# A change to a kernel

A Trainium2 kernel in Tile for eight cores. Each change is traced through the code before it is run; then its result is given, and at the end why.

## The kernel

This version passes the check below.

~~~python
import numpy as np
import ml_dtypes
import concourse.bass as bass
from concourse import mybir
BF = mybir.dt.bfloat16
F32 = mybir.dt.float32
ACT = mybir.ActivationFunctionType
ALU = mybir.AluOpType
ALL8 = ("core_a", "core_b", "hbm")
INV_FREQ = (
    "0000803fe5cf933fd5b0aa3f501cc53fa99ee33ff46c034096c4174044422f40c2624a4021b6694061f1864061d49b4000f3b340"
    "58cdcf4055f7ef40e68d0a4100002041dfc338410a5d5541646376412a438e413148a441bcb5bd41d612db4172fbfc41d5111242"
    "b9ad284279c94242c0ef604257e0814295fa95426031ad420000c842d6f4e642265a05431efe1943f4d331433e5a4d432b236d43"
    "c5eb8843271d9e434a96b64327d9d243d87bf343d8950c446d5822443b793b44b77d584400007a4406599044b0b0a644a67dc044"
    "f148de4467580045fb351445b7262b4571a44545dc3b6445b8c78345672d98454ebbaf4588eeca458957ea45934e0746"
)
def input_shard_spec():
    return {"L0_attn_x": (ALL8, None, None)}
def host_constants():
    inv = np.frombuffer(bytes.fromhex(INV_FREQ), dtype="<f4")
    pos = np.arange(512, dtype=np.float32)
    ang = (pos[:, None] * inv[None, :]).astype(np.float32).astype(np.float64)
    sin, cos = np.sin(ang).T, np.cos(ang).T
    c = np.concatenate([cos, cos], 0)
    s = np.concatenate([-sin, sin], 0)
    ident = np.eye(128)
    perm = np.roll(np.eye(128), 64, axis=1)
    return np.concatenate([ident, perm, np.fliplr(ident), c, s], 1).astype(ml_dtypes.bfloat16)
ENG = mybir.EngineType
def nat(t):
    return t.rearrange("d (h p c) -> d h c p", h=2, p=128)
def hcp(t):
    return t.rearrange("d (h c) p -> d h c p", h=2)
def kernel(tc, ins, outs):
    nc = tc.nc
    x = ins["L0_attn_x"]
    out = outs[0]
    w_in = ins["L0_attn_w"]
    const = nc.inline_tensor(host_constants(), name="host_consts")
    wext = nc.dram_tensor("wext", [1024], BF)
    sqd = nc.dram_tensor("sqd", [8, 512], BF)
    eps = 1e-5
    inv_s = float(1.0 / np.sqrt(128.0))
    with (
        tc.sbuf_pool(name="w", bufs=1) as wp,
        tc.sbuf_pool(name="a", bufs=1) as ap,
        tc.sbuf_pool(name="h", bufs=8) as hp,
        tc.psum_pool(name="pacc", bufs=1) as pacc,
    ):
        pools = {}
        def sb(shape, dt=BF, name=None, pool=ap):
            return pool.tile(shape, dt, name=name)
        def ps(shape, dt=F32, name=None):
            return pools["now"].tile(shape, dt, name=name, tag="w")
        with tc.manual_schedule(engines={ENG.PE, ENG.Activation, ENG.DVE, ENG.Pool, ENG.SP}):
            x_sb = sb([128, 4, 128], name="x_sb")
            nc.sync.dma_start(
                out=x_sb[:].rearrange("p (h c) d -> p h (c d)", h=2),
                in_=x[0].rearrange("(h p c) d -> p h (c d)", h=2, p=128),
            )
            wr = wp.tile([128, 8], BF, name="wr")
            nc.scalar.dma_start(out=wr[:], in_=ins["L0_ffn_W_router"][:, :])
            cols = wp.tile([128, 11], BF, name="cols")
            nc.scalar.dma_start(out=cols[:, 9:10], in_=ins["L0_attn_ln_w"][:].unsqueeze(1))
            nc.scalar.dma_start(out=cols[:, 10:11], in_=ins["L0_attn_ln_b"][:].unsqueeze(1))
            nc.scalar.preload_act_table(ACT.Silu)
            cst = wp.tile([128, 1408], BF, name="cst")
            nc.sync.dma_start(out=cst[:, 0:384], in_=const[:, 0:384])
            ident, perm, flip = cst[:, 0:128], cst[:, 128:256], cst[:, 256:384]
            uvw = wp.tile([128, 5, 128], BF, name="uvw")
            nc.sync.dma_start(out=uvw[:], in_=ins["L0_attn_uv_w"][:, :].rearrange("(c p) h -> p c h", p=128))
            nc.sync.dma_start(out=cols[:, 0:5].unsqueeze(2), in_=bass.AP(ins["L0_attn_uv_b"], 0, [[1, 128], [128, 5], [1, 1]]), allow_slow_non_contiguous=True)
            nc.sync.dma_start(out=cols[:, 5:7].unsqueeze(2), in_=bass.AP(ins["L0_attn_gamma"], 0, [[1, 128], [128, 2], [1, 1]]), allow_slow_non_contiguous=True)
            nc.sync.dma_start(out=cols[:, 7:9].unsqueeze(2), in_=bass.AP(ins["L0_attn_beta"], 0, [[1, 128], [128, 2], [1, 1]]), allow_slow_non_contiguous=True)
            nc.gpsimd.dma_start(out=wext[0:448].unsqueeze(1), in_=bass.AP(w_in, 126, [[0, 448], [1, 1]]))
            nc.sync.dma_start(out=bass.AP(wext, 448, [[127, 2], [1, 127], [1, 1]]), in_=bass.AP(w_in, 126, [[0, 2], [-1, 127], [1, 1]]), allow_slow_non_contiguous=True)
            nc.gpsimd.dma_start(out=wext[702:1024].unsqueeze(1), in_=bass.AP(w_in, 0, [[0, 322], [1, 1]]))
            vb = wp.tile([1, 256], BF, name="vb")
            nc.gpsimd.dma_start(out=vb[:], in_=ins["L0_attn_uv_b"][256:512].unsqueeze(0))
            wup = wp.tile([128, 9, 512], BF, name="wup")
            wdn = wp.tile([128, 9, 4, 128], BF, name="wdn")
            nc.sync.dma_start(out=cst[:, 384:1408], in_=const[:, 384:1408])
            nc.sync.dma_start(out=wup[:, 8, :], in_=ins["L0_ffn_W_sh_up"][:, :])
            nc.sync.dma_start(out=wdn[:, 8], in_=ins["L0_ffn_W_sh_down"][:, :].rearrange("(p c) d -> p c d", c=4))
            toep = wp.tile([128, 896], BF, name="toep")
            nc.sync.dma_start(out=toep[:], in_=bass.AP(wext, 0, [[1, 128], [1, 896]]))
            for g in range(4):
                es = slice(2 * g, 2 * g + 2)
                nc.sync.dma_start(out=wup[:, es, :], in_=ins["L0_ffn_W_up"][es, :, :].rearrange("e d h -> d e h"))
                nc.sync.dma_start(out=wdn[:, es], in_=ins["L0_ffn_W_down"][es, :, :].rearrange("e (p c) d -> p e c d", c=4))
            ow = wp.tile([128, 256], BF, name="ow")
            ob = wp.tile([1, 128], BF, name="ob")
            ones = wp.tile([128, 256], BF, name="ones")
            nc.vector.memset(ones[:], 1.0)
            nones = wp.tile([128, 128], BF, name="nones")
            nc.vector.memset(nones[:], -1.0 / 128.0)
            mhalf = wp.tile([128, 4], F32, name="mhalf")
            nc.vector.memset(mhalf[:], -0.5)
            phalf = wp.tile([128, 4, 2], F32, name="phalf")
            nc.vector.memset(phalf[:], 0.5)
            accs = [pacc.tile([128, 2, 128], F32, name=f"acc{h}") for h in range(2)]
            def warm(n):
                for _ in range(n):
                    nc.tensor.matmul(accs[1][:], lhsT=ones[:, 0:128], rhs=ones[:], start=True, stop=True)
            early = tc.psum_pool(name="pe", bufs=6)
            pools["now"] = early.__enter__()
            warm(11)
            pxT = ps([128, 4, 128], BF, "pxT")
            for k in range(4):
                nc.tensor.transpose(pxT[:, k, :], x_sb[:, k, :], ident)
            pcm = ps([128, 8], F32, "pcm")
            nc.tensor.matmul(pcm[:], lhsT=nones[:], rhs=wr[:], start=True, stop=True)
            warm(4)
            xT = sb([128, 4, 128], name="xT")
            nc.scalar.copy(xT[:], pxT[:])
            puvb = ps([128, 2, 128], BF, "puvb")
            nc.tensor.transpose(puvb[:, 0, :], uvw[:, 4, :], ident)
            nc.tensor.transpose(puvb[:, 1, :], uvw[:, 4, :], perm)
            puv = ps([128, 4, 128], BF, "puv")
            for k in range(4):
                nc.tensor.transpose(puv[:, k, :], uvw[:, k, :], ident)
            uvT = wp.tile([128, 6, 128], BF, name="uvT")
            nc.scalar.copy(uvT[:, 4:6, :], puvb[:])
            st = sb([128, 4, 6], F32, "st")
            mv = sb([128, 4, 2], F32, "mv")
            rr = sb([128, 2, 4], F32, "rr")
            rst = sb([128, 2, 4], F32, "rst")
            vec = wp.tile([128, 2, 11], F32, name="vec")
            cm = sb([128, 2, 8], name="cm", pool=wp)
            def stats(k):
                nc.vector.bn_stats(out=st[:, k, :], in_=x_sb[:, k, :])
            def aggr(k):
                nc.vector.bn_aggr(out=mv[:, k, :], in_=st[:, k, :])
            def var2(h):
                hs = slice(2 * h, 2 * h + 2)
                nc.vector.tensor_scalar(out=rr[:, 1, hs], in0=mv[:, hs, 1], scalar1=1.0 + eps, scalar2=eps * eps, op0=ALU.mult, op1=ALU.add)
                nc.gpsimd.tensor_tensor(out=rst[:, 1, hs], in0=rr[:, 1, hs], in1=mhalf[:, hs], op=ALU.pow)
            stats(0)
            stats(1)
            stats(2)
            aggr(0)
            aggr(1)
            stats(3)
            var2(0)
            aggr(2)
            aggr(3)
            nc.vector.tensor_copy(cm[:, 0, :], pcm[:])
            var2(1)
            nc.vector.tensor_scalar(out=rr[:, 0, :], in0=mv[:, :, 1], scalar1=eps, scalar2=None, op0=ALU.add)
            nc.gpsimd.tensor_tensor(out=rst[:, 0, :], in0=rr[:, 0, :], in1=mhalf[:], op=ALU.pow)
            nc.vector.tensor_tensor(out=cm[:, 1, :], in0=pcm[:], in1=cm[:, 0, :], op=ALU.subtract)
            nc.gpsimd.dma_start(out=ob[:], in_=ins["L0_attn_o_b"][:].unsqueeze(0))
            nc.gpsimd.dma_start(out=ow[:], in_=ins["L0_attn_o_w"][:, :])
            x2 = sb([128, 4, 128], name="x2")
            px2 = [ps([128, 2, 128], BF, f"px2{h}") for h in range(2)]
            x2T = sb([128, 512], name="x2T")
            def x2_half(h):
                for k in (2 * h, 2 * h + 1):
                    nc.vector.tensor_scalar(out=x2[:, k, :], in0=x_sb[:, k, :], scalar1=mv[:, k, 0:1], scalar2=rst[:, 1, k : k + 1], op0=ALU.subtract, op1=ALU.mult)
                    nc.tensor.transpose(px2[h][:, k - 2 * h, :], x2[:, k, :], ident)
            def x2T_half(h, eng):
                o = nat(x2T[:])[:, h]
                i = px2[h][:]
                if eng is nc.scalar:
                    nc.scalar.activation(o, i, ACT.Identity, bias=vec[:, 0, 10:11], scale=vec[:, 0, 9:10])
                else:
                    nc.vector.tensor_scalar(out=o, in0=i, scalar1=vec[:, 0, 9:10], scalar2=vec[:, 0, 10:11], op0=ALU.mult, op1=ALU.add)
            x2_half(0)
            nc.vector.tensor_copy(vec[:, 0, 9:11], cols[:, 9:11])
            x2T_half(0, nc.scalar)
            nc.scalar.copy(uvT[:, 0:4, :], puv[:])
            warm(1)
            pr = ps([128, 48], F32, "pr")
            for k in range(4):
                for j, r in enumerate((wr[:], cm[:, 0, :], cm[:, 1, :])):
                    nc.tensor.matmul(pr[:, 8 * k : 8 * k + 8], lhsT=xT[:, k, :], rhs=r, start=j == 0, stop=j == 2)
            lg = sb([128, 4, 8], F32, "lg")
            x2_half(1)
            nc.vector.tensor_copy(lg[:], pr[:, 0:32].rearrange("p (k e) -> p k e", k=4))
            warm(8)
            top = sb([128, 4, 8], F32, "top")
            for k in range(2):
                nc.vector.max(out=top[:, k, :], in_=lg[:, k, :])
            x2T_half(1, nc.vector)
            for k in range(2, 4):
                nc.vector.max(out=top[:, k, :], in_=lg[:, k, :])
            nc.vector.tensor_copy(vec[:, 0, 0:9], cols[:, 0:9])
            nc.tensor.matmul(pr[:, 32:41], lhsT=perm, rhs=cols[:, 0:9], start=True, stop=True)
            pba = [ps([128, 512], F32, f"pba{k}") for k in range(2)]
            nb = sb([128, 2, 512], name="nb")
            for k in range(2):
                nc.tensor.matmul(pba[k][:], lhsT=uvT[:, 4 + k, :], rhs=x2T[:], start=True, stop=True)
            tl = sb([128, 4, 2], F32, "tl")
            nc.vector.tensor_tensor(out=tl[:], in0=top[:, :, 0:2], in1=rst[:, 0, :].unsqueeze(2).to_broadcast([128, 4, 2]), op=ALU.mult)
            th = sb([128, 4, 2], F32, "th")
            nc.scalar.activation(th[:], tl[:], ACT.Tanh, scale=0.5)
            nc.vector.tensor_copy(vec[:, 1, 0:9], pr[:, 32:41])
            nc.scalar.activation(nb[:, 0, :], pba[0][:], ACT.Silu, bias=vec[:, 0, 4:5])
            nc.scalar.activation(nb[:, 1, :], pba[1][:], ACT.Silu, bias=vec[:, 1, 4:5])
            gb = sb([128, 2, 4], F32, "gb", wp)
            nc.vector.tensor_copy(gb[:], vec[:, :, 5:9])
            uT = sb([128, 2, 512], name="uT")
            pus = []
            for k in range(2):
                pu = ps([128, 512], F32, "pu")
                nc.tensor.matmul(pu[:], lhsT=uvT[:, k, :], rhs=x2T[:], start=True, stop=True)
                pus.append(pu)
            v = sb([128, 4, 256], name="v")
            def mm_v(g):
                pv = ps([128, 2, 256], F32, "pv")
                nc.tensor.matmul(pv[:], lhsT=ones[0:1, 0:128], rhs=vb[:].unsqueeze(1).to_broadcast([1, 2, 256]), start=True, stop=False)
                for k in range(2):
                    nc.tensor.matmul(pv[:, k, :], lhsT=x2T[:, bass.ts(2 * g + k, 128)], rhs=uvT[:, 2:4, :], start=False, stop=k == 1)
                return pv
            def act_v(g, pv):
                nc.scalar.activation(v[:, 2 * g : 2 * g + 2, :], pv[:], ACT.Silu)
            pv0 = mm_v(0)
            warm(4)
            xn = sb([128, 4, 128], name="xn")
            def norm(k):
                nc.vector.tensor_scalar(out=xn[:, k, :], in0=x_sb[:, k, :], scalar1=mv[:, k, 0:1], scalar2=rst[:, 0, k : k + 1], op0=ALU.subtract, op1=ALU.mult)
            pb = sb([128, 4, 2], F32, "pb")
            psm = sb([128, 4], F32, "psm")
            pi = sb([128, 4], F32, "pi")
            cw = sb([128, 4, 2], F32, "cw")
            norm(0)
            nc.vector.tensor_scalar(out=pb[:], in0=th[:], scalar1=0.5, scalar2=0.5, op0=ALU.mult, op1=ALU.add)
            norm(1)
            nc.vector.scalar_tensor_tensor(out=psm[:], in0=pb[:, :, 0], scalar=1e-6, in1=pb[:, :, 1], op0=ALU.add, op1=ALU.add)
            norm(2)
            nc.vector.reciprocal(pi[:], psm[:])
            norm(3)
            nc.vector.tensor_tensor(out=cw[:], in0=pb[:], in1=pi[:].unsqueeze(2).to_broadcast([128, 4, 2]), op=ALU.mult)
            nc.vector.tensor_scalar(out=gb[:, :, 0:4:2], in0=vec[:, :, 5:9:2], scalar1=inv_s, scalar2=None, op0=ALU.mult)
            ra = [sb([128, 2, 512], name=f"rope{j}") for j in range(2)]
            qk = sb([128, 2, 512], name="qk")
            def rope_ts(j, k):
                nc.vector.tensor_scalar(out=ra[j][:, k, :], in0=nb[:, k, :], scalar1=gb[:, k, j : j + 1], scalar2=gb[:, k, 2 + j : 3 + j], op0=ALU.mult, op1=ALU.add)
            rope_ts(0, 0)
            sq = sb([128, 4, 2], F32, "sq")
            nc.gpsimd.tensor_tensor(out=sq[:], in0=cw[:], in1=phalf[:], op=ALU.pow)
            resid = sb([128, 4, 128], F32, "resid")
            nc.gpsimd.tensor_tensor(out=resid[:], in0=x_sb[:], in1=xn[:], op=ALU.add)
            rope_t = cst[:, 384:1408].rearrange("p (k n) -> p k n", k=2)
            rope_ts(1, 0)
            rope_ts(0, 1)
            rope_ts(1, 1)
            m0 = sb([128, 4, 8], F32, "m0")
            m1 = sb([128, 4, 8], F32, "m1")
            nc.vector.tensor_tensor(out=m0[:], in0=lg[:], in1=top[:, :, 0:1].to_broadcast([128, 4, 8]), op=ALU.is_equal)
            nc.vector.tensor_tensor(out=m1[:], in0=lg[:], in1=top[:, :, 1:2].to_broadcast([128, 4, 8]), op=ALU.is_equal)
            nc.vector.tensor_tensor(out=ra[0][:], in0=ra[0][:], in1=rope_t, op=ALU.mult)
            nc.vector.tensor_tensor(out=m0[:], in0=m0[:], in1=sq[:, :, 0:1].to_broadcast([128, 4, 8]), op=ALU.mult)
            nc.vector.tensor_tensor(out=m1[:], in0=m1[:], in1=sq[:, :, 1:2].to_broadcast([128, 4, 8]), op=ALU.mult)
            sc = sb([128, 4, 8], name="sc")
            nc.vector.tensor_tensor(out=sc[:], in0=m0[:], in1=m1[:], op=ALU.add)
            nc.vector.tensor_tensor(out=qk[:, 0, :], in0=ra[0][:, 0, :], in1=ra[0][:, 1, :], op=ALU.add)
            nc.vector.tensor_tensor(out=ra[1][:], in0=ra[1][:], in1=rope_t, op=ALU.mult)
            nc.vector.tensor_tensor(out=qk[:, 1, :], in0=ra[1][:, 0, :], in1=ra[1][:, 1, :], op=ALU.add)
            pxn = ps([128, 4, 128], BF, "pxn")
            for k in range(4):
                nc.tensor.transpose(pxn[:, k, :], xn[:, k, :], ident)
            pv1 = mm_v(1)
            warm(4)
            xnT = sb([128, 512], name="xnT")
            nc.scalar.activation(uT[:, 0, :], pus[0][:], ACT.Silu, bias=vec[:, 0, 0:1])
            nc.scalar.copy(nat(xnT[:]), hcp(pxn[:]))
            nc.scalar.activation(uT[:, 1, :], pus[1][:], ACT.Silu, bias=vec[:, 0, 1:2])
            act_v(0, pv0)
            def open_acc(h):
                nc.tensor.matmul(accs[h][:], lhsT=ones[0:1, 0:128], rhs=ob[:].unsqueeze(1).to_broadcast([1, 2, 128]), start=True, stop=False)
            def down(hh, e, h, last):
                for cs in ((0, 1), (2, 3)):
                    for t in range(2):
                        for c in cs:
                            nc.tensor.matmul(accs[h][:, t, :], lhsT=hh[:, c, t:256:2], rhs=wdn[:, e, c, :], start=False, stop=last and t == 1 and c == 3)
            hsh = [sb([128, 4, 256], name=f"hsh{h}") for h in range(2)]
            def shared(h, g):
                p = ps([128, 2, 256], F32, "psh")
                for c in range(2):
                    nc.tensor.matmul(p[:, c, :], lhsT=wup[:, 8, 2 * g + c : 512 : 4], rhs=xnT[:, 256 * h : 256 * h + 256], start=True, stop=True)
                r = hp.tile([128, 2, 256], BF, name="rs", tag="r")
                nc.scalar.activation(r[:], p[:], ACT.Relu)
                nc.vector.tensor_tensor(out=hsh[h][:, 2 * g : 2 * g + 2, :], in0=r[:], in1=r[:], op=ALU.mult)
            shared(0, 0)
            warm(5)
            psc = ps([8, 4, 128], BF, "psc")
            for k in range(4):
                nc.tensor.transpose(psc[:, k, :], sc[:, k, :], ident)
            scT = sb([8, 512], name="scT")
            nc.scalar.copy(nat(scT[:]), hcp(psc[:]))
            nc.sync.dma_start(out=sqd[:, :], in_=scT[:])
            scb = sb([128, 8, 512], name="scb")
            for e0, e1 in ((2, 4), (4, 8)):
                nc.sync.dma_start(out=scb[:, e0:e1, :], in_=bass.AP(sqd, 512 * e0, [[0, 128], [512, e1 - e0], [1, 512]]))
            act_v(1, pv1)
            shared(0, 1)
            warm(3)
            xe = sb([128, 8, 512], name="xe")
            for e in range(2):
                p = ps([128, 512], F32, "pbc")
                nc.tensor.matmul(p[:], lhsT=ident[0:8, e : e + 1].to_broadcast([8, 128]), rhs=scT[:], start=True, stop=True)
                nc.vector.tensor_tensor(out=xe[:, e, :], in0=xnT[:], in1=p[:], op=ALU.mult)
            shared(1, 0)
            open_acc(0)
            shared(1, 1)
            kT = sb([128, 4, 512], name="kT")
            for c in range(4):
                if c < 2:
                    warm(1)
                if c == 2:
                    open_acc(1)
                    down(hsh[0], 8, 0, False)
                if c == 3:
                    down(hsh[1], 8, 1, False)
                pq = ps([128, 512], F32, "pq")
                nc.tensor.matmul(pq[:], lhsT=flip, rhs=toep[:, 384 - 128 * c : 896 - 128 * c], start=True, stop=False)
                nc.tensor.matmul(pq[:], lhsT=qk[:, 1, bass.ts(c, 128)], rhs=qk[:, 0, :], start=False, stop=True)
                r = hp.tile([128, 512], BF, name="rk", tag="r")
                nc.scalar.activation(r[:], pq[:], ACT.Relu)
                nc.vector.tensor_tensor(out=kT[:, c, :], in0=r[:], in1=r[:], op=ALU.mult)
            early.__exit__(None, None, None)
            late = tc.psum_pool(name="pl", bufs=3, reuse_waits="tile")
            pools["now"] = late.__enter__()
            g_ = sb([128, 2, 512], name="g_")
            owT = wp.tile([128, 2, 128], BF, name="owT")
            def make_xe(e, eng):
                eng.tensor_tensor(out=xe[:, e, :], in0=xnT[:], in1=scb[:, e, :], op=ALU.mult)
            units = [(0, 0), (1, 0), (0, 1), (1, 1)]
            units += [(e, 0) for e in range(2, 8)] + [(e, 1) for e in range(2, 8)]
            pool_sq = {2, 5}
            hhs = {}
            pend = []
            def up(i):
                e, h = units[i]
                ts = slice(256 * h, 256 * h + 256)
                src = xnT[:, ts] if e == 8 else xe[:, e, ts]
                hh = hp.tile([128, 4, 256], BF, name="hh", tag="hh")
                eng = nc.gpsimd if i in pool_sq else nc.vector
                p = ps([128, 4, 256], F32, "pup")
                r = hp.tile([128, 4, 256], BF, name="r", tag="r")
                for c in range(4):
                    nc.tensor.matmul(p[:, c, :], lhsT=wup[:, e, c:512:4], rhs=src, start=True, stop=True)
                for cs in (slice(0, 2), slice(2, 4)) if i >= len(units) - 2 else (slice(0, 4),):
                    nc.scalar.activation(r[:, cs, :], p[:, cs, :], ACT.Relu)
                    eng.tensor_tensor(out=hh[:, cs, :], in0=r[:, cs, :], in1=r[:, cs, :], op=ALU.mult)
                hhs[i] = hh
                pend.append((i + (5 if i in pool_sq else 2), i))
            mines = [sb([128, 2, 128], name=f"mine{h}") for h in range(2)]
            def finish(h):
                nc.vector.tensor_tensor(out=mines[h][:], in0=accs[h][:], in1=resid[:, 2 * h : 2 * h + 2, :], op=ALU.add)
            def attn_out():
                for h in range(2):
                    for t in range(2):
                        for e in range(2):
                            nc.tensor.matmul(accs[h][:, t, :], lhsT=g_[:, e, 256 * h + t : 256 * h + 256 : 2], rhs=owT[:, e, :], start=False, stop=False)
            pas = []
            def attn_av(c):
                if c == 0:
                    pas.append(ps([128, 2, 512], F32, "pa"))
                for e in range(2):
                    nc.tensor.matmul(pas[0][:, e, :], lhsT=v[:, c, bass.ts(e, 128)], rhs=kT[:, c, :], start=c == 0, stop=c == 3)
            def attn_gate():
                nc.vector.tensor_tensor(out=g_[:], in0=pas[0][:], in1=uT[:], op=ALU.mult)
                po = ps([128, 2, 128], BF, "po")
                for k in range(2):
                    nc.tensor.transpose(po[:, k, :], ow[:, bass.ts(k, 128)], ident)
                nc.vector.tensor_copy(owT[:], po[:])
            n = len(units)
            done = {0: 0, 1: 0}
            total = {h: sum(1 for u in units if u[1] == h) for h in range(2)}
            for i in range(n + 6):
                if i == 2:
                    attn_av(0)
                    attn_av(1)
                if i == 3:
                    attn_av(2)
                    attn_av(3)
                    make_xe(2, nc.vector)
                    make_xe(3, nc.vector)
                    attn_gate()
                if i == 5:
                    attn_out()
                if 4 <= i < 8:
                    make_xe(i, nc.vector)
                if i < n:
                    up(i)
                for t, j in sorted(pend):
                    if t <= i:
                        pend.remove((t, j))
                        h = units[j][1]
                        done[h] += 1
                        down(hhs.pop(j), units[j][0], h, done[h] == total[h])
                        if done[h] == total[h]:
                            finish(h)
            late.__exit__(None, None, None)
        every = [ap.tile([128, 8, 256], BF, name=f"every{h}") for h in range(2)]
        with tc.collective(replica_groups=[list(range(8))], shared_outs=[t[:] for t in every], sems=2) as cc:
            for h in range(2):
                cc.remote_dma_broadcast_einops(every[h][:], mines[h][:].rearrange("p c d -> p (c d)"), remote_sem=cc.sems[h], repeat="R p f -> S p R f")
            for h in range(2):
                cc.wait_inc(cc.sems[h], 16, acquire=[every[h][:]])
        for h in range(2):
            nc.sync.dma_start(
                out=out[:, 256 * h : 256 * h + 256, :].rearrange("r (p c) d -> p r (c d)", c=2),
                in_=every[h][:],
            )
~~~

## The check

Each version is built for the chip and then run in the instruction-level simulator with its race detector on. The run must end, and the outputs must be finite and agree with the reference within bounds. A version can fail by a data race, a semaphore race, a deadlock, NaN or inf, wrong values, a read of memory that it has not written, or a refusal by the build. The simulator fills memory that was never written with NaN and refuses most reads of bytes that still belong to an earlier tile. Tile gives a tile its slot at its first write; tiles of one tag take their slots in the order in which the code first writes them, while other ready work may be reordered; a deadlock over slots is found when the kernel is built.

## Change 1, to the kernel above

~~~diff
--- before.py
+++ after.py
@@ -84,12 +84,14 @@
             nc.sync.dma_start(out=wdn[:, 8], in_=ins["L0_ffn_W_sh_down"][:, :].rearrange("(p c) d -> p c d", c=4))
             toep = wp.tile([128, 896], BF, name="toep")
             nc.sync.dma_start(out=toep[:], in_=bass.AP(wext, 0, [[1, 128], [1, 896]]))
+            ow = wp.tile([128, 256], BF, name="ow")
+            ob = wp.tile([1, 128], BF, name="ob")
+            nc.sync.dma_start(out=ow[:], in_=ins["L0_attn_o_w"][:, :])
+            nc.sync.dma_start(out=ob[:], in_=ins["L0_attn_o_b"][:].unsqueeze(0))
             for g in range(4):
                 es = slice(2 * g, 2 * g + 2)
                 nc.sync.dma_start(out=wup[:, es, :], in_=ins["L0_ffn_W_up"][es, :, :].rearrange("e d h -> d e h"))
                 nc.sync.dma_start(out=wdn[:, es], in_=ins["L0_ffn_W_down"][es, :, :].rearrange("e (p c) d -> p e c d", c=4))
-            ow = wp.tile([128, 256], BF, name="ow")
-            ob = wp.tile([1, 128], BF, name="ob")
             ones = wp.tile([128, 256], BF, name="ones")
             nc.vector.memset(ones[:], 1.0)
             nones = wp.tile([128, 128], BF, name="nones")
@@ -149,8 +151,6 @@
             nc.vector.tensor_scalar(out=rr[:, 0, :], in0=mv[:, :, 1], scalar1=eps, scalar2=None, op0=ALU.add)
             nc.gpsimd.tensor_tensor(out=rst[:, 0, :], in0=rr[:, 0, :], in1=mhalf[:], op=ALU.pow)
             nc.vector.tensor_tensor(out=cm[:, 1, :], in0=pcm[:], in1=cm[:, 0, :], op=ALU.subtract)
-            nc.gpsimd.dma_start(out=ob[:], in_=ins["L0_attn_o_b"][:].unsqueeze(0))
-            nc.gpsimd.dma_start(out=ow[:], in_=ins["L0_attn_o_w"][:, :])
             x2 = sb([128, 4, 128], name="x2")
             px2 = [ps([128, 2, 128], BF, f"px2{h}") for h in range(2)]
             x2T = sb([128, 512], name="x2T")
@@ -181,30 +181,57 @@
             top = sb([128, 4, 8], F32, "top")
             for k in range(2):
                 nc.vector.max(out=top[:, k, :], in_=lg[:, k, :])
+            nmr = sb([128, 4], F32, "nmr")
+            nc.vector.scalar_tensor_tensor(out=nmr[:], in0=mv[:, :, 0], scalar=-1.0, in1=rst[:, 0, :], op0=ALU.mult, op1=ALU.mult)
             x2T_half(1, nc.vector)
             for k in range(2, 4):
                 nc.vector.max(out=top[:, k, :], in_=lg[:, k, :])
+            tl = sb([128, 4, 2], F32, "tl")
+            nc.vector.tensor_tensor(out=tl[:], in0=top[:, :, 0:2], in1=rst[:, 0, :].unsqueeze(2).to_broadcast([128, 4, 2]), op=ALU.mult)
             nc.vector.tensor_copy(vec[:, 0, 0:9], cols[:, 0:9])
             nc.tensor.matmul(pr[:, 32:41], lhsT=perm, rhs=cols[:, 0:9], start=True, stop=True)
+            xn = sb([128, 4, 128], name="xn")
+            def norm(k, eng):
+                eng.tensor_scalar(out=xn[:, k, :], in0=x_sb[:, k, :], scalar1=rst[:, 0, k : k + 1], scalar2=nmr[:, k : k + 1], op0=ALU.mult, op1=ALU.add)
+            norm(0, nc.gpsimd)
+            norm(1, nc.gpsimd)
             pba = [ps([128, 512], F32, f"pba{k}") for k in range(2)]
             nb = sb([128, 2, 512], name="nb")
             for k in range(2):
                 nc.tensor.matmul(pba[k][:], lhsT=uvT[:, 4 + k, :], rhs=x2T[:], start=True, stop=True)
-            tl = sb([128, 4, 2], F32, "tl")
-            nc.vector.tensor_tensor(out=tl[:], in0=top[:, :, 0:2], in1=rst[:, 0, :].unsqueeze(2).to_broadcast([128, 4, 2]), op=ALU.mult)
             th = sb([128, 4, 2], F32, "th")
             nc.scalar.activation(th[:], tl[:], ACT.Tanh, scale=0.5)
+            nc.scalar.activation(nb[:, 0, :], pba[0][:], ACT.Silu, bias=vec[:, 0, 4:5])
             nc.vector.tensor_copy(vec[:, 1, 0:9], pr[:, 32:41])
-            nc.scalar.activation(nb[:, 0, :], pba[0][:], ACT.Silu, bias=vec[:, 0, 4:5])
-            nc.scalar.activation(nb[:, 1, :], pba[1][:], ACT.Silu, bias=vec[:, 1, 4:5])
+            norm(2, nc.vector)
+            norm(3, nc.vector)
             gb = sb([128, 2, 4], F32, "gb", wp)
+            pb = sb([128, 4, 2], F32, "pb")
+            psm = sb([128, 4], F32, "psm")
+            pi = sb([128, 4], F32, "pi")
+            cw = sb([128, 4, 2], F32, "cw")
+            nc.vector.tensor_scalar(out=pb[:], in0=th[:], scalar1=0.5, scalar2=0.5, op0=ALU.mult, op1=ALU.add)
             nc.vector.tensor_copy(gb[:], vec[:, :, 5:9])
+            nc.vector.scalar_tensor_tensor(out=psm[:], in0=pb[:, :, 0], scalar=1e-6, in1=pb[:, :, 1], op0=ALU.add, op1=ALU.add)
+            nc.vector.tensor_scalar(out=gb[:, :, 0:4:2], in0=vec[:, :, 5:9:2], scalar1=inv_s, scalar2=None, op0=ALU.mult)
+            nc.vector.reciprocal(pi[:], psm[:])
+            nc.vector.tensor_tensor(out=cw[:], in0=pb[:], in1=pi[:].unsqueeze(2).to_broadcast([128, 4, 2]), op=ALU.mult)
+            sq = sb([128, 4, 2], F32, "sq")
+            nc.gpsimd.tensor_tensor(out=sq[:], in0=cw[:], in1=phalf[:], op=ALU.pow)
+            resid = sb([128, 4, 128], F32, "resid")
+            nc.gpsimd.tensor_tensor(out=resid[:], in0=x_sb[:], in1=xn[:], op=ALU.add)
             uT = sb([128, 2, 512], name="uT")
             pus = []
             for k in range(2):
                 pu = ps([128, 512], F32, "pu")
                 nc.tensor.matmul(pu[:], lhsT=uvT[:, k, :], rhs=x2T[:], start=True, stop=True)
                 pus.append(pu)
+            pxn = ps([128, 4, 128], BF, "pxn")
+            for k in range(4):
+                nc.tensor.transpose(pxn[:, k, :], xn[:, k, :], ident)
+            xnT = sb([128, 512], name="xnT")
+            nc.scalar.copy(nat(xnT[:]), hcp(pxn[:]))
+            nc.scalar.activation(nb[:, 1, :], pba[1][:], ACT.Silu, bias=vec[:, 1, 4:5])
             v = sb([128, 4, 256], name="v")
             def mm_v(g):
                 pv = ps([128, 2, 256], F32, "pv")
@@ -214,66 +241,17 @@
                 return pv
             def act_v(g, pv):
                 nc.scalar.activation(v[:, 2 * g : 2 * g + 2, :], pv[:], ACT.Silu)
-            pv0 = mm_v(0)
-            warm(4)
-            xn = sb([128, 4, 128], name="xn")
-            def norm(k):
-                nc.vector.tensor_scalar(out=xn[:, k, :], in0=x_sb[:, k, :], scalar1=mv[:, k, 0:1], scalar2=rst[:, 0, k : k + 1], op0=ALU.subtract, op1=ALU.mult)
-            pb = sb([128, 4, 2], F32, "pb")
-            psm = sb([128, 4], F32, "psm")
-            pi = sb([128, 4], F32, "pi")
-            cw = sb([128, 4, 2], F32, "cw")
-            norm(0)
-            nc.vector.tensor_scalar(out=pb[:], in0=th[:], scalar1=0.5, scalar2=0.5, op0=ALU.mult, op1=ALU.add)
-            norm(1)
-            nc.vector.scalar_tensor_tensor(out=psm[:], in0=pb[:, :, 0], scalar=1e-6, in1=pb[:, :, 1], op0=ALU.add, op1=ALU.add)
-            norm(2)
-            nc.vector.reciprocal(pi[:], psm[:])
-            norm(3)
-            nc.vector.tensor_tensor(out=cw[:], in0=pb[:], in1=pi[:].unsqueeze(2).to_broadcast([128, 4, 2]), op=ALU.mult)
-            nc.vector.tensor_scalar(out=gb[:, :, 0:4:2], in0=vec[:, :, 5:9:2], scalar1=inv_s, scalar2=None, op0=ALU.mult)
+            def act_u(k):
+                nc.scalar.activation(uT[:, k, :], pus[k][:], ACT.Silu, bias=vec[:, 0, k : k + 1])
             ra = [sb([128, 2, 512], name=f"rope{j}") for j in range(2)]
             qk = sb([128, 2, 512], name="qk")
+            rope_t = cst[:, 384:1408].rearrange("p (k n) -> p k n", k=2)
             def rope_ts(j, k):
                 nc.vector.tensor_scalar(out=ra[j][:, k, :], in0=nb[:, k, :], scalar1=gb[:, k, j : j + 1], scalar2=gb[:, k, 2 + j : 3 + j], op0=ALU.mult, op1=ALU.add)
-            rope_ts(0, 0)
-            sq = sb([128, 4, 2], F32, "sq")
-            nc.gpsimd.tensor_tensor(out=sq[:], in0=cw[:], in1=phalf[:], op=ALU.pow)
-            resid = sb([128, 4, 128], F32, "resid")
-            nc.gpsimd.tensor_tensor(out=resid[:], in0=x_sb[:], in1=xn[:], op=ALU.add)
-            rope_t = cst[:, 384:1408].rearrange("p (k n) -> p k n", k=2)
-            rope_ts(1, 0)
-            rope_ts(0, 1)
-            rope_ts(1, 1)
-            m0 = sb([128, 4, 8], F32, "m0")
-            m1 = sb([128, 4, 8], F32, "m1")
-            nc.vector.tensor_tensor(out=m0[:], in0=lg[:], in1=top[:, :, 0:1].to_broadcast([128, 4, 8]), op=ALU.is_equal)
-            nc.vector.tensor_tensor(out=m1[:], in0=lg[:], in1=top[:, :, 1:2].to_broadcast([128, 4, 8]), op=ALU.is_equal)
-            nc.vector.tensor_tensor(out=ra[0][:], in0=ra[0][:], in1=rope_t, op=ALU.mult)
-            nc.vector.tensor_tensor(out=m0[:], in0=m0[:], in1=sq[:, :, 0:1].to_broadcast([128, 4, 8]), op=ALU.mult)
-            nc.vector.tensor_tensor(out=m1[:], in0=m1[:], in1=sq[:, :, 1:2].to_broadcast([128, 4, 8]), op=ALU.mult)
-            sc = sb([128, 4, 8], name="sc")
-            nc.vector.tensor_tensor(out=sc[:], in0=m0[:], in1=m1[:], op=ALU.add)
-            nc.vector.tensor_tensor(out=qk[:, 0, :], in0=ra[0][:, 0, :], in1=ra[0][:, 1, :], op=ALU.add)
-            nc.vector.tensor_tensor(out=ra[1][:], in0=ra[1][:], in1=rope_t, op=ALU.mult)
-            nc.vector.tensor_tensor(out=qk[:, 1, :], in0=ra[1][:, 0, :], in1=ra[1][:, 1, :], op=ALU.add)
-            pxn = ps([128, 4, 128], BF, "pxn")
-            for k in range(4):
-                nc.tensor.transpose(pxn[:, k, :], xn[:, k, :], ident)
-            pv1 = mm_v(1)
-            warm(4)
-            xnT = sb([128, 512], name="xnT")
-            nc.scalar.activation(uT[:, 0, :], pus[0][:], ACT.Silu, bias=vec[:, 0, 0:1])
-            nc.scalar.copy(nat(xnT[:]), hcp(pxn[:]))
-            nc.scalar.activation(uT[:, 1, :], pus[1][:], ACT.Silu, bias=vec[:, 0, 1:2])
-            act_v(0, pv0)
-            def open_acc(h):
-                nc.tensor.matmul(accs[h][:], lhsT=ones[0:1, 0:128], rhs=ob[:].unsqueeze(1).to_broadcast([1, 2, 128]), start=True, stop=False)
-            def down(hh, e, h, last):
-                for cs in ((0, 1), (2, 3)):
-                    for t in range(2):
-                        for c in cs:
-                            nc.tensor.matmul(accs[h][:, t, :], lhsT=hh[:, c, t:256:2], rhs=wdn[:, e, c, :], start=False, stop=last and t == 1 and c == 3)
+            def rope_mul(j):
+                nc.vector.tensor_tensor(out=ra[j][:], in0=ra[j][:], in1=rope_t, op=ALU.mult)
+            def rope_add(j):
+                nc.vector.tensor_tensor(out=qk[:, j, :], in0=ra[j][:, 0, :], in1=ra[j][:, 1, :], op=ALU.add)
             hsh = [sb([128, 4, 256], name=f"hsh{h}") for h in range(2)]
             def shared(h, g):
                 p = ps([128, 2, 256], F32, "psh")
@@ -281,9 +259,37 @@
                     nc.tensor.matmul(p[:, c, :], lhsT=wup[:, 8, 2 * g + c : 512 : 4], rhs=xnT[:, 256 * h : 256 * h + 256], start=True, stop=True)
                 r = hp.tile([128, 2, 256], BF, name="rs", tag="r")
                 nc.scalar.activation(r[:], p[:], ACT.Relu)
-                nc.vector.tensor_tensor(out=hsh[h][:, 2 * g : 2 * g + 2, :], in0=r[:], in1=r[:], op=ALU.mult)
-            shared(0, 0)
-            warm(5)
+                return lambda: nc.vector.tensor_tensor(out=hsh[h][:, 2 * g : 2 * g + 2, :], in0=r[:], in1=r[:], op=ALU.mult)
+            def open_acc(h):
+                nc.tensor.matmul(accs[h][:], lhsT=ones[0:1, 0:128], rhs=ob[:].unsqueeze(1).to_broadcast([1, 2, 128]), start=True, stop=False)
+            def down(hh, e, h, last=False):
+                for cs in ((0, 1), (2, 3)):
+                    for t in range(2):
+                        for c in cs:
+                            nc.tensor.matmul(accs[h][:, t, :], lhsT=hh[:, c, t:256:2], rhs=wdn[:, e, c, :], start=False, stop=last and t == 1 and c == 3)
+            pv0 = mm_v(0)
+            warm(2)
+            act_u(0)
+            for k in range(2):
+                rope_ts(0, k)
+                rope_ts(1, k)
+            s00 = shared(0, 0)
+            act_v(0, pv0)
+            act_u(1)
+            warm(2)
+            s01 = shared(0, 1)
+            pv1 = mm_v(1)
+            warm(4)
+            m0 = sb([128, 4, 8], F32, "m0")
+            m1 = sb([128, 4, 8], F32, "m1")
+            sc = sb([128, 4, 8], name="sc")
+            nc.vector.tensor_tensor(out=m0[:], in0=lg[:], in1=top[:, :, 0:1].to_broadcast([128, 4, 8]), op=ALU.is_equal)
+            nc.vector.tensor_tensor(out=m1[:], in0=lg[:], in1=top[:, :, 1:2].to_broadcast([128, 4, 8]), op=ALU.is_equal)
+            nc.vector.tensor_tensor(out=m0[:], in0=m0[:], in1=sq[:, :, 0:1].to_broadcast([128, 4, 8]), op=ALU.mult)
+            nc.vector.tensor_tensor(out=m1[:], in0=m1[:], in1=sq[:, :, 1:2].to_broadcast([128, 4, 8]), op=ALU.mult)
+            nc.vector.tensor_tensor(out=sc[:], in0=m0[:], in1=m1[:], op=ALU.add)
+            s00()
+            rope_mul(0)
             psc = ps([8, 4, 128], BF, "psc")
             for k in range(4):
                 nc.tensor.transpose(psc[:, k, :], sc[:, k, :], ident)
@@ -294,105 +300,110 @@
             for e0, e1 in ((2, 4), (4, 8)):
                 nc.sync.dma_start(out=scb[:, e0:e1, :], in_=bass.AP(sqd, 512 * e0, [[0, 128], [512, e1 - e0], [1, 512]]))
             act_v(1, pv1)
-            shared(0, 1)
-            warm(3)
+            s10 = shared(1, 0)
+            warm(1)
             xe = sb([128, 8, 512], name="xe")
             for e in range(2):
                 p = ps([128, 512], F32, "pbc")
                 nc.tensor.matmul(p[:], lhsT=ident[0:8, e : e + 1].to_broadcast([8, 128]), rhs=scT[:], start=True, stop=True)
                 nc.vector.tensor_tensor(out=xe[:, e, :], in0=xnT[:], in1=p[:], op=ALU.mult)
-            shared(1, 0)
             open_acc(0)
-            shared(1, 1)
-            kT = sb([128, 4, 512], name="kT")
-            for c in range(4):
-                if c < 2:
-                    warm(1)
-                if c == 2:
-                    open_acc(1)
-                    down(hsh[0], 8, 0, False)
-                if c == 3:
-                    down(hsh[1], 8, 1, False)
-                pq = ps([128, 512], F32, "pq")
-                nc.tensor.matmul(pq[:], lhsT=flip, rhs=toep[:, 384 - 128 * c : 896 - 128 * c], start=True, stop=False)
-                nc.tensor.matmul(pq[:], lhsT=qk[:, 1, bass.ts(c, 128)], rhs=qk[:, 0, :], start=False, stop=True)
-                r = hp.tile([128, 512], BF, name="rk", tag="r")
-                nc.scalar.activation(r[:], pq[:], ACT.Relu)
-                nc.vector.tensor_tensor(out=kT[:, c, :], in0=r[:], in1=r[:], op=ALU.mult)
+            s11 = shared(1, 1)
+            owT = wp.tile([128, 2, 128], BF, name="owT")
+            po = ps([128, 2, 128], BF, "po")
+            for k in range(2):
+                nc.tensor.transpose(po[:, k, :], ow[:, bass.ts(k, 128)], ident)
+            nc.vector.tensor_copy(owT[:], po[:])
             early.__exit__(None, None, None)
             late = tc.psum_pool(name="pl", bufs=3, reuse_waits="tile")
             pools["now"] = late.__enter__()
+            kT = sb([128, 4, 512], name="kT")
             g_ = sb([128, 2, 512], name="g_")
-            owT = wp.tile([128, 2, 128], BF, name="owT")
-            def make_xe(e, eng):
-                eng.tensor_tensor(out=xe[:, e, :], in0=xnT[:], in1=scb[:, e, :], op=ALU.mult)
-            units = [(0, 0), (1, 0), (0, 1), (1, 1)]
-            units += [(e, 0) for e in range(2, 8)] + [(e, 1) for e in range(2, 8)]
-            pool_sq = {2, 5}
+            mines = [sb([128, 2, 128], name=f"mine{h}") for h in range(2)]
+            units = [(0, 0), (1, 0), (0, 1), (1, 1)] + [(e, 0) for e in range(2, 8)] + [(e, 1) for e in range(2, 8)]
             hhs = {}
-            pend = []
-            def up(i):
+            pas = []
+            def U(i):
                 e, h = units[i]
-                ts = slice(256 * h, 256 * h + 256)
-                src = xnT[:, ts] if e == 8 else xe[:, e, ts]
-                hh = hp.tile([128, 4, 256], BF, name="hh", tag="hh")
-                eng = nc.gpsimd if i in pool_sq else nc.vector
                 p = ps([128, 4, 256], F32, "pup")
                 r = hp.tile([128, 4, 256], BF, name="r", tag="r")
+                hh = hp.tile([128, 4, 256], BF, name="hh", tag="hh")
                 for c in range(4):
-                    nc.tensor.matmul(p[:, c, :], lhsT=wup[:, e, c:512:4], rhs=src, start=True, stop=True)
+                    nc.tensor.matmul(p[:, c, :], lhsT=wup[:, e, c:512:4], rhs=xe[:, e, 256 * h : 256 * h + 256], start=True, stop=True)
                 for cs in (slice(0, 2), slice(2, 4)) if i >= len(units) - 2 else (slice(0, 4),):
                     nc.scalar.activation(r[:, cs, :], p[:, cs, :], ACT.Relu)
-                    eng.tensor_tensor(out=hh[:, cs, :], in0=r[:, cs, :], in1=r[:, cs, :], op=ALU.mult)
+                    nc.vector.tensor_tensor(out=hh[:, cs, :], in0=r[:, cs, :], in1=r[:, cs, :], op=ALU.mult)
                 hhs[i] = hh
-                pend.append((i + (5 if i in pool_sq else 2), i))
-            mines = [sb([128, 2, 128], name=f"mine{h}") for h in range(2)]
-            def finish(h):
-                nc.vector.tensor_tensor(out=mines[h][:], in0=accs[h][:], in1=resid[:, 2 * h : 2 * h + 2, :], op=ALU.add)
-            def attn_out():
-                for h in range(2):
-                    for t in range(2):
-                        for e in range(2):
-                            nc.tensor.matmul(accs[h][:, t, :], lhsT=g_[:, e, 256 * h + t : 256 * h + 256 : 2], rhs=owT[:, e, :], start=False, stop=False)
-            pas = []
-            def attn_av(c):
+            def D(i, last=False):
+                down(hhs.pop(i), *units[i], last)
+            def P(g):
+                pq = ps([128, 2, 512], F32, "pq")
+                for k in range(2):
+                    c = 2 * g + k
+                    nc.tensor.matmul(pq[:, k, :], lhsT=flip, rhs=toep[:, 384 - 128 * c : 896 - 128 * c], start=True, stop=False)
+                    nc.tensor.matmul(pq[:, k, :], lhsT=qk[:, 1, bass.ts(c, 128)], rhs=qk[:, 0, :], start=False, stop=True)
+                r = hp.tile([128, 2, 512], BF, name="rk", tag="r")
+                nc.scalar.activation(r[:], pq[:], ACT.Relu)
+                nc.vector.tensor_tensor(out=kT[:, 2 * g : 2 * g + 2, :], in0=r[:], in1=r[:], op=ALU.mult)
+            def A(c):
                 if c == 0:
                     pas.append(ps([128, 2, 512], F32, "pa"))
                 for e in range(2):
                     nc.tensor.matmul(pas[0][:, e, :], lhsT=v[:, c, bass.ts(e, 128)], rhs=kT[:, c, :], start=c == 0, stop=c == 3)
-            def attn_gate():
-                nc.vector.tensor_tensor(out=g_[:], in0=pas[0][:], in1=uT[:], op=ALU.mult)
-                po = ps([128, 2, 128], BF, "po")
-                for k in range(2):
-                    nc.tensor.transpose(po[:, k, :], ow[:, bass.ts(k, 128)], ident)
-                nc.vector.tensor_copy(owT[:], po[:])
-            n = len(units)
-            done = {0: 0, 1: 0}
-            total = {h: sum(1 for u in units if u[1] == h) for h in range(2)}
-            for i in range(n + 6):
-                if i == 2:
-                    attn_av(0)
-                    attn_av(1)
-                if i == 3:
-                    attn_av(2)
-                    attn_av(3)
-                    make_xe(2, nc.vector)
-                    make_xe(3, nc.vector)
-                    attn_gate()
-                if i == 5:
-                    attn_out()
-                if 4 <= i < 8:
-                    make_xe(i, nc.vector)
-                if i < n:
-                    up(i)
-                for t, j in sorted(pend):
-                    if t <= i:
-                        pend.remove((t, j))
-                        h = units[j][1]
-                        done[h] += 1
-                        down(hhs.pop(j), units[j][0], h, done[h] == total[h])
-                        if done[h] == total[h]:
-                            finish(h)
+            def O(h):
+                for t in range(2):
+                    for e in range(2):
+                        nc.tensor.matmul(accs[h][:, t, :], lhsT=g_[:, e, 256 * h + t : 256 * h + 256 : 2], rhs=owT[:, e, :], start=False, stop=False)
+            def X(e):
+                nc.vector.tensor_tensor(out=xe[:, e, :], in0=xnT[:], in1=scb[:, e, :], op=ALU.mult)
+            def finish(h):
+                nc.vector.tensor_tensor(out=mines[h][:], in0=accs[h][:], in1=resid[:, 2 * h : 2 * h + 2, :], op=ALU.add)
+            s01()
+            rope_add(0)
+            rope_mul(1)
+            U(0)
+            rope_add(1)
+            s10()
+            s11()
+            U(1)
+            down(hsh[0], 8, 0)
+            U(2)
+            open_acc(1)
+            down(hsh[1], 8, 1)
+            P(0)
+            D(0)
+            P(1)
+            D(1)
+            U(3)
+            A(0)
+            A(1)
+            X(2)
+            D(2)
+            A(2)
+            A(3)
+            X(3)
+            U(4)
+            nc.vector.tensor_tensor(out=g_[:], in0=pas[0][:], in1=uT[:], op=ALU.mult)
+            D(3)
+            U(5)
+            D(4)
+            X(4)
+            O(0)
+            X(5)
+            U(6)
+            D(5)
+            O(1)
+            X(6)
+            U(7)
+            D(6)
+            X(7)
+            for i in range(8, 16):
+                U(i)
+                D(i - 1, i - 1 == 9)
+                if i == 10:
+                    finish(0)
+            D(15, True)
+            finish(1)
             late.__exit__(None, None, None)
         every = [ap.tile([128, 8, 256], BF, name=f"every{h}") for h in range(2)]
         with tc.collective(replica_groups=[list(range(8))], shared_outs=[t[:] for t in every], sems=2) as cc:
~~~

### Trace

1. Hunks in diff order.
 - `ow` and `ob` tiles move up; their loads go from the Pool queue to `nc.sync`, ahead of the expert weights.
 - The two `nc.gpsimd.dma_start` lines for them are removed.
 - New F32 `[128, 4]` tile `nmr`. `tl` moves up; `norm` takes an engine and uses `rst` and `nmr`, with two calls on Pool and two on DVE. The first Silu moves before the `vec[:, 1, 0:9]` copy. The routing weights, `sq`, `resid`, `pxn` and `xnT` move up, and the second Silu goes after `xnT`.
 - Rope becomes helpers. `shared` returns its square as a lambda. `act_u` is split out.
 - Early PSUM order changes; `po`/`owT` enter the early pool; `pq` leaves for the late pool as `[128, 2, 512]` F32.
 - The unit loop becomes an explicit list of `U`, `D`, `P`, `A`, `O`, `X`; all squares are on DVE.

2. The loads. Every read of `ob` (`open_acc`) and `ow` (the `po` transposes) comes after the loads in code. A casting DMA must come from Pool by the Trainium skill's DMA page; does leaving Pool break a cast? The source dtypes of `o_w` and `o_b` are not printed. The sibling `L0_attn_uv_b` is loaded into BF tiles both through `nc.sync` (`cols[:, 0:5]`) and through Pool (`vb`), so Pool was not needed for that input. A small uncertainty remains for the other two.

3. `norm`. `nmr` = (mean · −1) · rstd from `mv[:, :, 0]` and `rst[:, 0, :]`; both are written earlier, the second by the Pool pow. Then `xn` = x·rstd + nmr = (x − mean)·rstd, the old value up to fp32 rounding. The Pool operands are SBUF `x_sb`, `xn` and two F32 `[128, 1]` scalars of one dtype; none lies in PSUM. Pool order is norm 0, norm 1, `sq` pow, `resid`. `resid` reads slices 2 and 3 from DVE, a cross-engine dependency that Tile tracks.

4. Can the routing chain loop? DVE issues `tl`, the `vec` copies, norms 2 and 3, then `pb`, which needs `th` on ACT, which needs only `tl`. `psm`, `pi` and `cw` follow in DVE order and `sq` after them on Pool. The early Silu reads `vec[:, 0, 4:5]`, written by the `cols[:, 0:9]` copy above it; the second reads `vec[:, 1, 4:5]` after its copy. `gb` is copied whole and its even columns are then overwritten by the scaled ones, in that order. No edge points backwards.

5. Early slots (6), in first-write order: pxT, pcm, puvb, puv, px20, pr, px21, pba0, pba1, pu0, pu1, pxn, pv0, psh00, psh01, pv1, psc, psh10, pbc, pbc, psh11, po.
 - px21, pba0 and pba1 wait the `xT` copy, the `cm` subtract and the first `uvT` copy, in the order in which these finish; pu0 and pu1 likely wait `x2T_half(0)` and the second `uvT` copy, which stand in that order on ACT.
 - pxn likely waits `x2T_half(1)`, and pv0 pr's last read, the `vec[:, 1, 0:9]` copy, which DVE issues before norms 2 and 3.
 - psh00 likely waits the first Silu, and psh01 the `xnT` copy. The second Silu stands after the `xnT` copy on ACT, which needs only pxn, earlier on PE.
 - pv1 waits the second Silu, psc `act_u(0)`, psh10 the psh00 Relu, the two pbc `act_v(0)` and `act_u(1)`, psh11 the psh01 Relu, po the `scT` copy.
 ACT order is th, nb0, xnT, nb1, u0, s00, v0, u1, s01, scT, v1, s10, s11, and each needs only PE work already earlier in the PE order. No slot cycle.

6. Do deferred squares outlive a slot? The `r` tag has 8 slots: s00, s01, s10, s11, U0, U1, U2, P0 fill them; P1 takes s00's, whose square ran before `rope_mul(0)`. U3 takes s01's, squared first in the late section. The lambdas read only SBUF `r`, so running them after `early.__exit__` touches no PSUM. Their `h` and `g` are arguments of each call, not loop variables.

7. Late pool: 3 slots of 4 KiB, two banks each, 6 banks beside two for `accs`. `pq[:, k, :]` is 2 KiB, one bank per group, so the `start=True` of k=1 cannot clear k=0's bits. Slot order U0, U1, U2, P0, P1, U3, pa, U4, U5, U6: P0 waits U0's Relu, P1 U1's, U3 U2's, pa P0's, U4 P1's, U5 U3's, U6 U4's, which comes before pa's reader, the `g_` multiply. DVE has U4's square, then `g_`, then U5's square; `g_` needs A(3), which PE issues before U(4). So U6 opens.

8. PE against DVE at the head: DVE runs s01, rope_add 0, rope_mul 1, U0 square, rope_add 1, s10, s11, U1, U2, P0. U0 needs only `xe[:, 0]`. Does P(0), needing both `qk` halves, sit before anything rope_add 1 needs? That add waits behind U0's square, whose matmuls precede P(0). `down(hsh[1])` needs s10 and s11, whose Relus precede U0's on ACT. Closed.

9. Coverage. Units 4 to 9 use experts 2 to 7 for h=0: X(2) precedes U(4), X(3) precedes U(4) too, X(4) and X(5) precede U(6), X(6) U(7), X(7) U(8). `scb` covers 2 to 7. D runs 0 to 6 by hand, 7 to 14 in the loop, then 15: sixteen pops. For i=8, U(8) then D(7); for i=10, U(10), D(9, True), `finish(0)`; for i=15, U(15), D(14), then D(15, True), `finish(1)`. Unit 9 is h=0's last and unit 15 h=1's.

10. Accumulators. `warm` starts groups in `accs[1]`; its last call precedes the pbc loop, while `open_acc(1)` comes after U(2). `open_acc(0)` precedes `down(hsh[0])`. O(0) and O(1) precede the closing D calls, and `owT` is written in the early section. `finish(0)` reads `accs[0]` while later D calls write `accs[1]`, another bank, so it raises no `PSUM_COLLISION` under the skill's PSUM page.

11. Arithmetic elsewhere is regrouped only: P(g) covers c = 2g, 2g+1 and writes `kT[:, 2g:2g+2]`; A(0) and A(1) start and A(2), A(3) end the same sums. The `rk` tile grows to 2 KiB, which the `r` tag already had.

12. Weighed: no fault was found. The riskiest new access is a later unit's reuse of `pa`'s slot, closed by the `g_` multiply standing ahead of U(5) in DVE order and after A(3) on PE. What is left is a build rule on the Pool `tensor_scalar` or a dtype not printed. The forecast is a pass.

Verdict before the run: it passes the check (chance of passing: 86 in 100).

### Result

The version passed the check.

## Why change 1 passed

A near version deadlocked:

~~~text
concourse.bass_interp.DeadlockException: Deadlock detected!
Core 0, ins I-393, BassTilePoolBoundary (release boundary of pool pe) from kernel.py::316 deadlocked waiting for instruction I-416, InstTensorCopy from kernel.py::367 to complete in instruction I-393
Core 0, ins I-393, BassTilePoolBoundary (release boundary of pool pe) from kernel.py::316 deadlocked waiting for instruction I-841, BassTileRelease from test.py::544 to start in instruction I-393
Core 0, ins I-394, BassTilePoolBoundary (alloc boundary of pool pl) from kernel.py::318 deadlocked waiting for instruction I-393, BassTilePoolBoundary (release boundary of pool pe) from kernel.py::316 to start in instruction I-394
[cut]
~~~

From that version to this one:

~~~diff
--- before.py
+++ after.py
@@ -314,4 +314,5 @@
             for k in range(2):
                 nc.tensor.transpose(po[:, k, :], ow[:, bass.ts(k, 128)], ident)
+            nc.vector.tensor_copy(owT[:], po[:])
             early.__exit__(None, None, None)
             late = tc.psum_pool(name="pl", bufs=3, reuse_waits="tile")
@@ -365,5 +366,4 @@
             s10()
             s11()
-            nc.vector.tensor_copy(owT[:], po[:])
             U(1)
             down(hsh[0], 8, 0)
~~~

The easiest place to break is the exit of the early PSUM pool. `po` is now an early-pool tile, and its last reader is `nc.vector.tensor_copy(owT[:], po[:])`, which stands before `early.__exit__(None, None, None)`.

In the near version that copy stood after `s11()`, behind `U(0)` in the code. The message says that `I-393`, the release boundary of pool `pe`, waits for the tensor copy `I-416` to complete and for a tile release, `I-841` (likely `po`'s). `I-394`, the alloc boundary of `pl`, waits for `I-393`.

The rest is cut, so the closing edge is likely this: on DVE the copy stood behind `U(0)`'s square, which needs a Relu of a tile from `pl`, which cannot open before `I-394`. That is a cycle.

Deciding rule, from the message: the late pool opens only after the early pool's release boundary, which waits for the early tiles' readers. So DVE work behind late-pool work must not hold an early tile. With the copy before the exit, it needs only PE transposes, and DVE's earlier work needs nothing from `pl`. The deferred `s01()`, `s10()` and `s11()` read `r` in SBUF, so they may cross the boundary. Before the change `po` came from the late pool, so its copy there was safe.

On a chip. No chip run of this version is shown, and a pass in the simulator leaves that open.

The trace in hindsight. The forecast was right. Step 6 comes nearest to the deciding point: it checks that the lambdas crossing `early.__exit__` touch no PSUM. Step 10 notes that `owT` is written in the early section, but not that the pool boundary depends on it.

One sentence of step 8 is false: "U0 needs only `xe[:, 0]`". `U(0)` also reads `wup[:, 0]` and takes its `pup` tile from `pl`, so it needs the early pool released. That omitted edge is the likely link in the near version's cycle.

Three smaller statements are also wrong or loose. Step 1 says that `po`/`owT` enter the early pool, but only `po` does: `owT` is an SBUF tile of `wp`. Step 5 says that each ACT instruction in its list needs only PE work, but `th` reads `tl` and the Silus of `nb` and `uT` read `vec`, all written by DVE. Step 11 says that A(0) and A(1) start the sums and A(2), A(3) end them, but by `start=c == 0, stop=c == 3` only A(0) starts them and only A(3) ends them. None of the three changes the forecast.

Step 12 names the reuse of `pa`'s slot as the riskiest access; the near run points to the boundary. The pass settles for the checker the doubts left in steps 2 and 12: the `ow`/`ob` loads off Pool and the Pool `tensor_scalar`.

To carry over. When a change moves a PSUM tile into a pool that closes before another opens, check that the tile's last reader does not stand, on its engine's queue, behind work that needs a tile of the later pool.
